# A change to a kernel

A Trainium2 kernel in raw Bass. Each change is traced through the code before it is run; then its result is given, and at the end why.

## The kernel

This version passes the check below. Parts that the changes do not touch are left out, as marked.

~~~python
from contextlib import ExitStack
import concourse.bass as bass
from concourse import mybir
P = 128
F32 = mybir.dt.float32
I32 = mybir.dt.int32
ALU = mybir.AluOpType
ACT = mybir.ActivationFunctionType
AX_X = mybir.AxisListType.X
DVE = mybir.EngineType.DVE
LN_EPS = 1e-5
RING = 16
HALF = RING // 2
FREED = 4
SPAN = 2 * RING
SELS = 8
SUMS = 4
GROUP = 7
ROUTED = 2
class Chain:
    def __init__(self, eng, sem):
        self.eng, self.sem, self.n, self.loop = eng, sem, 0, None
    def value(self):
        if self.loop is None:
            return self.n
        i, start, per = self.loop
        return i * per + self.n
    def __call__(self, ins):
        self.n += 1
        ins.then_inc(self.sem, 1)
        self.eng.wait_ge(self.sem, self.value())
    def enter(self, i, per):
        self.loop = (i, self.n, per)
    def leave(self, passes):
        _, start, per = self.loop
        assert self.n - start == per, (self.n - start, per)
        self.n, self.loop = start + per * passes, None
def gnn_moe(nc, x, src_rows, dst_rows, weight_rows, src_cols, dst_cols, weight_cols, epsilon,
            w1t, w2t, gnn_rows, g1t, beta1t, wr, br, ln_gt, ln_bt, expert_w1, expert_w2,
            expert_bias, consts, out):
    NODES, D = x.shape
    NT = NODES // P
    NG = NT // GROUP
    ET = src_rows.shape[0]
    STEPS = ET + NT - 1
    PASSES = STEPS // RING
    BORDER_PASSES = (NT - 1) // RING
    SPANS = ET // SPAN
    REST_PASSES = (ET - SPANS * SPAN) // RING
    HID = w1t.shape[1]
    DC, HC = D // P, HID // P
    E, _, FF = expert_w1.shape
    FC = FF // P
    SLOT_TILES = (ROUTED * NODES + E * (P - 1)) // P
    BOUND = 512
    assert ET % RING == 0 and (NT - 1) % RING == 0 and NG * GROUP == NT and D == 256 and FF == 1024
    x_scratch = nc.dram_tensor("normed_nodes", (NODES, D), F32, kind="Internal").ap()
    SLOT_W = D + 2
    slot_in = nc.dram_tensor("slot_inputs", (SLOT_TILES * P, SLOT_W), F32, kind="Internal").ap()
    with ExitStack() as ctx:
        def sb(name, shape, dt=F32):
            return ctx.enter_context(nc.sbuf_tensor(name, shape, dt))
        def sem(name):
            return ctx.enter_context(nc.semaphore(name))
        region_a = sb("region_a", [P, E * DC * FF])
        region_b = sb("region_b", [P, E * FC * D])
        agg = sb("agg", [P, NT * D])
        const = sb("const", [P, 4 * P + 2])
        ident, before, iota, ones = (const[:, n * P:(n + 1) * P] for n in range(4))
        bank = [ctx.enter_context(nc.psum_tensor(f"bank{n}", [P, BOUND], F32)) for n in range(8)]
        xn = region_a[:, 0:NT * D]
        used = [0]
        def carve(n, dt=F32):
            at = used[0]
            used[0] += n
            assert used[0] <= E * FC * D
            view = region_b[:, at:at + n]
            return view if dt is F32 else view.bitcast(dt)
# ... lines 79 to 94 left out
        empty_slot = sb("empty_slot", [P, SLOT_W])
        ln_eps = sb("ln_eps", [P, 1])
        COLS = STEPS + RING
        src_sb, lo_sb = carve(COLS, I32), carve(COLS, I32)
        rel_sb, wgt_sb, dstf = carve(COLS), carve(COLS), carve(ET)
        dst_sb = carve(ET, I32)
        gathered = carve(RING * D).rearrange("p (r d) -> p r d", r=RING)
        select = carve(SELS * P).rearrange("p (r d) -> p r d", r=SELS)
        staged = carve(2 * RING, I32)
        border = carve(5 * P)
        border_rows = carve(3 * P)
        border_at = carve(1, I32)
        stats = carve(GROUP * 6)
        moments = carve(GROUP * 2)
        rstd = carve(GROUP)
        at = NT * D
        views = []
        for width in (HID, HID, D, D, D, D, D, D, 6, 2, 1):
# ... lines 113 to 116 left out
        used[0] = 0
        scores, onehot0, onehot1, both, work, running, other = (carve(NT * E) for _ in range(7))
        per_token = [carve(NT) for _ in range(4)]
        ahead = [carve(E) for _ in range(5)]
        ends = carve(P * E)
        expert_f = carve(P)
        row_stage = carve(GROUP * ROUTED * SLOT_W).rearrange("p (k c d) -> p k c d", k=GROUP, c=ROUTED)
        token_ids = carve(NT, I32)
        place_stage = carve(GROUP * ROUTED, I32)
        used_agg = [0]
# ... lines 127 to 134 left out
        bias = carve_agg(2 * (FF + D)).rearrange("p (r d) -> p r d", r=2)
# ... lines 136 to 139 left out
        w2_all = region_b
        s_const = sem("const_loaded")
        s_edges = sem("edges_loaded")
        s_x = sem("x_loaded")
        s_dve = sem("dve_step")
        s_sqrt_in = sem("variance_ready")
        s_sqrt = sem("deviation_ready")
        s_xn = sem("normed_ready")
        s_xn_stored = sem("normed_stored")
        s_dstf = sem("dst_float_ready")
        s_bcast = sem("first_dst_spread")
# ... lines 151 to 155 left out
        s_staged = sem("indices_staged")
        s_gather = [sem(f"gathered{n}") for n in range(RING)]
        s_select = sem("selection_ready")
        s_partial = sem("partial_sum_ready")
        s_added = sem("partial_sum_added")
        s_claimed = sem("slots_claimed")
        s_param = sem("parameters_loaded")
        s_zero = sem("zero_tile_ready")
        s_cleared = sem("slots_cleared")
        s_xg = sem("x_tile_loaded")
        s_x1 = sem("x1_ready")
        s_node = sem("node_layer_step")
        s_x1_stored = sem("x1_stored")
# ... lines 169 to 175 left out
        s_wait = sem("pool_waited")
        s_settle = sem("dve_settled")
        s_weights = sem("expert_weights_loaded")
        s_xin = [sem(f"slot_rows_loaded{r}") for r in range(2)]
        s_bias = [sem(f"bias_loaded{r}") for r in range(2)]
        s_xt, s_xs, s_f1, s_hb, s_ht, s_ge, s_f2, s_ys = (sem(n) for n in (
            "slot_rows_turned", "slot_rows_scaled", "up_ready", "up_biased", "up_turned", "gelu_ready", "down_ready", "down_biased"))
# ... lines 183 to 187 left out
        def group_rows(dram, g):
            return dram[bass.ds(g * (GROUP * P), GROUP * P), :].rearrange("(t p) d -> p t d", p=P)
        def tiled(view):
            return view.rearrange("p (t d) -> p t d", d=D)
        PER_TILE = 13
        LOOKED = 2
        PAIRS = (SLOT_TILES - LOOKED) // 2
        @block.sync
        def _(sp):
            for src, dst in ((dst_cols, dst_sb), (src_cols, src_sb[:, NT - 1:STEPS]), (weight_cols, wgt_sb[:, NT - 1:STEPS])):
                sp.dma_start(dst, src).then_inc(s_edges, 16)
            sp.dma_start(const[:, :], consts).then_inc(s_const, 16)
            sp.dma_start(tiled(xn), x.rearrange("(t p) d -> p t d", p=P)).then_inc(s_x, 16)
            for g in range(NG):
                sp.wait_ge(s_xn, g + 1)
                sp.dma_start(group_rows(x_scratch, g), tiled(xn[:, g * GROUP * D:(g + 1) * GROUP * D])).then_inc(s_xn_stored, 16)
            params = ((w1_sb[:, :].rearrange("p (c n) -> p c n", c=DC), w1t.rearrange("(c p) n -> p c n", p=P)),
                      (w2_sb[:, :].rearrange("p (c n) -> p c n", c=HC), w2t.rearrange("(c p) n -> p c n", p=P)),
# ... lines 206 to 208 left out
                      (eps_col, epsilon.to_broadcast([P, 1])))
            for dst, src in params:
                sp.dma_start(dst, src).then_inc(s_param, 16)
            sp.wait_ge(s_zero, 3)
            sp.dma_start(slot_in.rearrange("(t p) d -> p t d", p=P),
                         empty_slot[:, :].rearrange("p (t d) -> p t d", t=1).to_broadcast([P, SLOT_TILES, SLOT_W])).then_inc(s_cleared, 16)
            sp.dma_start(out[NODES:NODES + P, :], empty_slot[:, 0:D]).then_inc(s_cleared, 16)
            def node_rows(dram, t):
                return dram[bass.ds(t * P, P), :]
            sp.dma_start(x_tile, node_rows(x, 0)).then_inc(s_xg, 16)
            with sp.Fori(0, NT - 1) as t:
                sp.wait_ge(s_x1, t + 1)
                sp.dma_start(node_rows(out, t), x_tile).then_inc(s_x1_stored, 16)
                sp.wait_ge(s_x1_stored, t * 16 + 16)
                sp.wait_ge(s_y, t + 1)
                sp.dma_start(x_tile, node_rows(x, t + 1)).then_inc(s_xg, 16)
            sp.wait_ge(s_x1, NT)
            sp.dma_start(node_rows(out, NT - 1), x_tile).then_inc(s_x1_stored, 16)
            sp.wait_ge(s_routed, 1)
            for e in range(E):
                sp.dma_start(w1_all[:, e * DC * FF:(e + 1) * DC * FF].rearrange("p (c n) -> p c n", c=DC),
                             expert_w1[e].rearrange("(c p) n -> p c n", p=P)).then_inc(s_weights, 16)
            for k in range(GROUP):
                sp.wait_ge(s_sent[k], 16 * ROUTED * NG)
            sp.wait_ge(s_x1_stored, 16 * NT)
            for e in range(E):
                sp.dma_start(w2_all[:, e * FC * D:(e + 1) * FC * D].rearrange("p (c n) -> p c n", c=FC),
                             expert_w2[e].rearrange("(c p) n -> p c n", p=P)).then_inc(s_weights, 16)
            def load_rows(j, r):
                sp.dma_start(x_in[:, r, :], slot_in[bass.ds(j * P, P), 0:D]).then_inc(s_xin[r], 16)
            def load_meta(j, r):
                sp.dma_start(meta[:, r, :], slot_in[bass.ds(j * P, P), D:SLOT_W]).then_inc(s_meta[r], 16)
            def load_bias(j, r):
                e = sp.value_load(tile_expert[0:1, bass.ds(j, 1)], min_val=0, max_val=E - 1)
                sp.dma_start(bias[:, r, :], expert_bias[bass.ds(e, 1), :].to_broadcast([P, FF + D])).then_inc(s_bias[r], 16)
            AHEAD = 2 * LOOKED
            def slot_tile(j, r, m):
                load_more = not isinstance(j, int) or j + AHEAD < SLOT_TILES
                if load_more:
                    sp.wait_ge(s_xt, j + LOOKED + 1)
                    load_rows(j + AHEAD, r)
                more = load_more or j + LOOKED < SLOT_TILES
                if more:
                    sp.wait_ge(s_ys, j + 2)
                    load_bias(j + LOOKED, r)
                sp.wait_ge(s_y_added[r], m * 16 + 16)
                if more:
                    load_meta(j + LOOKED, r)
                    sp.sem_inc(s_y_free, 1)
            for j in range(LOOKED):
                load_rows(j, j)
                load_meta(j, j)
                load_bias(j, j)
            for j in range(LOOKED):
                sp.wait_ge(s_xt, j + 1)
                load_rows(j + LOOKED, j)
            SP_PAIRS = (SLOT_TILES - AHEAD) // 2
# ... lines 266 to 270 left out
            for r in range(2):
                sp.wait_ge(s_y_added[r], 16 * ((SLOT_TILES + 1 - r) // 2))
        @block.scalar
        def _(act):
            for g in range(NG):
                act.wait_ge(s_sqrt_in, g + 1)
                nc.scalar.activation(rstd[:, :], moments[:, 1::2], ACT.Sqrt).then_inc(s_sqrt, 1)
            act.wait_ge(s_param, 160)
            act.wait_ge(s_zero, 2)
            def deviation(t, n):
                act.wait_ge(s_var, t * 4 + n + 1)
                nc.scalar.activation(n_rstd, n_moments[:, 1:2], ACT.Sqrt, bias=ln_eps[:, :]).then_inc(s_dev, 1)
            def node_tile(t):
                act.wait_ge(s_h0t, t + 1)
                nc.scalar.copy(h0t, bank[4][:, 0:D]).then_inc(s_h0c, 1)
                deviation(t, 0)
                act.wait_ge(s_z1t, t + 1)
                for c in range(HC):
                    ins = nc.scalar.activation(act1t[:, c * P:(c + 1) * P], bank[6][:, c * P:(c + 1) * P], ACT.Relu,
                                               bias=beta1_col[:, c:c + 1], scale=g1_col[:, c:c + 1])
                ins.then_inc(s_a1, 1)
                deviation(t, 1)
                deviation(t, 2)
                act.wait_ge(s_yt, t + 1)
                nc.scalar.copy(yt, bank[4][:, 0:D]).then_inc(s_yc, 1)
                deviation(t, 3)
            act.wait_ge(s_plan, 1)
            with act.Fori(0, NT) as t:
                node_tile(t)
            act.wait_ge(s_shift, 1)
            nc.scalar.activation(scores, work, ACT.Exp).then_inc(s_exp, 1)
            def slot_tile(j):
                for half in range(2):
                    act.wait_ge(s_ht, j * 2 + half + 1)
                    nc.scalar.activation(hid_t[:, half * BOUND:(half + 1) * BOUND], bank[half][:, :], ACT.Gelu).then_inc(s_ge, 1)
            with act.Fori(0, PAIRS) as i:
                for r in range(2):
                    slot_tile(i * 2 + r)
            for j in range(2 * PAIRS, SLOT_TILES):
                slot_tile(j)
        @block.gpsimd
        def _(pool):
            nc.gpsimd.memset(empty_slot[:, 0:D + 1], 0.0).then_inc(s_zero, 1)
            nc.gpsimd.memset(ln_eps[:, :], LN_EPS).then_inc(s_zero, 1)
            pool.wait_ge(s_border_at, 1)
            for n, rows in enumerate((src_rows, dst_rows, weight_rows)):
                dst = border_rows[:, n * P:(n + 1) * P]
                pool.indirect_dma_start(dst[0:NT - 1, :] if n == 2 else dst[0:NT - 1, :].bitcast(I32), None, rows,
                                        bass.IndirectOffsetOnAxis(ap=border_at[0:NT - 1, :], axis=0)).then_inc(s_border_rows, 16)
            pool.wait_ge(s_xn_stored, 16 * NG)
            pool.wait_ge(s_plan, 1)
            with pool.Fori(0, PASSES // 2) as pair:
                for half in range(4):
                    i, first = pair * 2 + half // 2, half % 2 * HALF
                    now = staged[:, half * HALF:(half + 1) * HALF]
                    nc.gpsimd.tensor_copy(now, src_sb[:, bass.ds(i * RING + first, HALF)]).then_inc(s_staged, 1)
                    pool.wait_ge(s_staged, pair * 4 + half + 1)
                    for k in range(first, first + HALF):
                        if k % FREED == 0:
                            pool.wait_ge(s_partial, i * RING + k + FREED)
                            pool.sem_inc(s_wait, 1)
                        pool.indirect_dma_start(gathered[:, k, :], None, x_scratch,
                                                bass.IndirectOffsetOnAxis(ap=now[:, k - first:k - first + 1], axis=0)).then_inc(s_gather[k], 16)
            pool.wait_ge(s_cleared, 32)
            with pool.Fori(0, NG) as g:
                for k in range(GROUP):
                    pool.wait_ge(s_row, g * GROUP + k + 1)
                    pool.sem_inc(s_wait, 1)
                    for c in range(ROUTED):
                        at = place_stage[:, c * GROUP + k:c * GROUP + k + 1]
                        pool.indirect_dma_start(slot_in, bass.IndirectOffsetOnAxis(ap=at, axis=0), row_stage[:, k, c, :], None).then_inc(s_sent[k], 16)
            pool.wait_ge(s_x1_stored, 16 * NT)
            def add_outputs(j, r, m_last):
                if m_last is not None:
                    pool.wait_ge(s_y_added[1 - r], m_last * 16 + 16)
                pool.wait_ge(s_yw, j + 1)
                pool.sem_inc(s_wait, 1)
                pool.indirect_dma_start(out, bass.IndirectOffsetOnAxis(ap=meta[:, r, 1:2].bitcast(I32), axis=0), y_sb[:, r, :], None,
                                        compute_op=ALU.add).then_inc(s_y_added[r], 16)
            add_outputs(0, 0, None)
            with pool.Fori(0, (SLOT_TILES - 1) // 2) as i:
                add_outputs(i * 2 + 1, 1, i)
                add_outputs(i * 2 + 2, 0, i)
            if SLOT_TILES % 2 == 0:
                add_outputs(SLOT_TILES - 1, 1, (SLOT_TILES - 1) // 2)
        @block.tensor
        def _(pe):
# ... lines 358 to 360 left out
            CH = ET // 4
# ... lines 362 to 366 left out
            def turn(dst, src, chunks):
                for c in range(chunks):
                    ins = nc.tensor.transpose(dst[:, c * P:(c + 1) * P], src[:, c * P:(c + 1) * P], ident)
                return ins
            def product(dst, left, right, chunks, n):
                for c in range(chunks):
                    ins = nc.tensor.matmul(dst, left[:, c * P:(c + 1) * P], right[:, c * n:(c + 1) * n], start=(c == 0), stop=(c == chunks - 1))
                return ins
            def sum_step(i, k):
                pe.wait_ge(s_select, i * RING + k + 1)
                pe.wait_ge(s_gather[k], i * 16 + 16)
                pe.wait_ge(s_added, i * RING + k + 1)
                nc.tensor.matmul(bank[k % SUMS][:, 0:D], select[:, k % SELS, :], gathered[:, k, :], start=True, stop=True).then_inc(s_partial, 1)
            def node_tile(t):
                yield 4
                pe.wait_ge(s_h0, t + 1)
                turn(bank[4], h0, DC).then_inc(s_h0t, 1)
                for c in range(DC):
                    yield 2 - c
                    if c == 0:
                        pe.wait_ge(s_h0c, t + 1)
                    ins = nc.tensor.matmul(bank[5][:, 0:HID], h0t[:, c * P:(c + 1) * P], w1_sb[:, c * HID:(c + 1) * HID], start=(c == 0), stop=(c == DC - 1))
                ins.then_inc(s_m1, 1)
                yield 5
                pe.wait_ge(s_z1, t + 1)
                turn(bank[6], hidden, HC).then_inc(s_z1t, 1)
                yield 2
                for c in range(HC):
                    yield 1
                    if c == 0:
                        pe.wait_ge(s_a1, t + 1)
                    ins = nc.tensor.matmul(bank[7][:, 0:D], act1t[:, c * P:(c + 1) * P], w2_sb[:, c * D:(c + 1) * D], start=(c == 0), stop=(c == HC - 1))
                ins.then_inc(s_m2, 1)
                yield 9
                pe.wait_ge(s_y, t + 1)
                turn(bank[4], normed, DC).then_inc(s_yt, 1)
                yield 2
                pe.wait_ge(s_yc, t + 1)
                for c in range(DC):
                    ins = nc.tensor.matmul(bank[5][:, 0:E], yt[:, c * P:(c + 1) * P], wr_sb[:, c * E:(c + 1) * E], start=(c == 0), stop=(c == DC - 1))
                ins.then_inc(s_lg, 1)
            pe.wait_ge(s_param, 160)
            with pe.Fori(0, BORDER_PASSES) as i:
                for k in range(RING):
                    sum_step(i, k)
            tiles_done = pe.alloc_register("tiles_done_pe")
            pe.reg_mov(tiles_done, 0)
            with pe.Fori(0, SPANS) as i:
                complete = pe.value_load(lo_sb[0:1, bass.ds(i * SPAN + (NT - 1), 1)], min_val=0, max_val=NT)
# ... lines 416 to 431 left out
            with pe.Fori(PASSES - REST_PASSES, PASSES) as i:
                for k in range(RING):
                    sum_step(i, k)
            with pe.Fori(0, NT):
                with pe.If_lt(tiles_done, NT):
                    for _ in node_tile(pe.snap(tiles_done, min_val=0, max_val=NT - 1)):
                        pass
                    pe.reg_add(tiles_done, tiles_done, 1)
            pe.wait_ge(s_both, 1)
            nc.tensor.matmul(bank[0][:, 0:NT * E], before, both, start=True, stop=True).then_inc(s_count, 1)
            nc.tensor.matmul(bank[1][:, 0:NT * E], ones, both, start=True, stop=True).then_inc(s_count, 1)
            pe.wait_ge(s_weights, 32 * E)
            def turn_rows(j, r, m):
                pe.wait_ge(s_xin[r], m * 16 + 16)
                for c in range(DC):
                    ins = nc.tensor.transpose(bank[4][:, c * P:(c + 1) * P], x_in[:, r, c * P:(c + 1) * P], ident)
                ins.then_inc(s_xt, 1)
            def up(j, r, e):
                pe.wait_ge(s_xs, j + 1)
                for half in range(2):
                    for c in range(DC):
                        w = w1_all[:, bass.ds(e * (DC * FF) + (c * FF + half * BOUND), BOUND)]
                        ins = nc.tensor.matmul(bank[2 + half][:, :], xt[:, r, c * P:(c + 1) * P], w, start=(c == 0), stop=(c == DC - 1))
                    ins.then_inc(s_f1, 1)
            def turn_hidden(j):
                for half in range(2):
                    pe.wait_ge(s_hb, j * 2 + half + 1)
                    for c in range(4):
                        at = half * BOUND + c * P
                        ins = nc.tensor.transpose(bank[half][:, c * P:(c + 1) * P], hid[:, at:at + P], ident)
                    ins.then_inc(s_ht, 1)
# ... lines 463 to 470 left out
            turn_rows(0, 0, 0)
            up(0, 0, e0)
            turn_rows(1, 1, 0)
            def slot_tile(j, r, m, e, e_next):
                turn_hidden(j)
                if e_next is not None:
                    up(j + 1, 1 - r, e_next)
                if m is not None:
                    turn_rows(j + 2, r, m + 1)
                pe.wait_ge(s_ys, j + 1)
                down(j, e)
# ... lines 482 to 489 left out
        def _(dve):
            chain = Chain(dve, s_dve)
            GE = NT * E
            dve.wait_ge(s_edges, 48)
            dve.tensor_copy(dstf, dst_sb).then_inc(s_dstf, 1)
            dve.memset(src_sb[:, STEPS:COLS], 0)
            dve.memset(agg[:, :], 0.0)
            CH = ET // 4
            for n in range(4):
                dve.wait_ge(s_bcast, n + 1)
                chain(dve.tensor_copy(lo_sb[:, NT - 1 + n * CH:NT - 1 + (n + 1) * CH], bank[n][:, 0:CH]))
            chain(dve.tensor_scalar(lo_sb[:, NT - 1:STEPS], lo_sb[:, NT - 1:STEPS], 7, None, ALU.arith_shift_right))
            lo_f = gathered[:, 0:7, :].rearrange("p r d -> p (r d)")[:, 0:ET]
            chain(dve.tensor_copy(lo_f, lo_sb[:, NT - 1:STEPS]))
            chain(dve.scalar_tensor_tensor(out=rel_sb[:, NT - 1:STEPS], in0=lo_f, scalar=-128.0, in1=dstf, op0=ALU.mult, op1=ALU.add))
            junk = gathered[:, 7:14, :].rearrange("p r d -> p (r d)")[0:NT - 1, 0:ET]
            cnt, base, dead = (border[0:NT - 1, 3 * P + n:3 * P + n + 1] for n in range(3))
            dve.wait_ge(s_const, 16)
            dve.tensor_scalar(empty_slot[:, D + 1:D + 2].bitcast(I32), const[:, 4 * P + 1:4 * P + 2], float(NODES), None, ALU.add).then_inc(s_zero, 1)
            border_of = const[0:NT - 1, 4 * P:4 * P + 1]
            chain(dve.tensor_scalar(junk, lo_f[0:NT - 1, :], border_of, None, ALU.is_lt))
            chain(dve.tensor_reduce(cnt, junk, AX_X, ALU.add))
            dve.tensor_scalar(dead, cnt, 0.5, 65536.0, ALU.is_lt, ALU.mult)
            dve.tensor_scalar(border_at[0:NT - 1, :], cnt, -1.0, 0.0, ALU.add, ALU.max).then_inc(s_border_at, 1)
            dve.wait_ge(s_border_rows, 48)
            chain(dve.tensor_scalar(base, border_of, -128.0, None, ALU.mult))
            dve.tensor_copy(border[0:NT - 1, 0:P], border_rows[0:NT - 1, 0:P].bitcast(I32))
            dve.tensor_copy(border[0:NT - 1, 2 * P:3 * P], border_rows[0:NT - 1, 2 * P:3 * P])
            chain(dve.tensor_scalar(base, base, dead, None, ALU.add))
            dve.tensor_scalar(border[0:NT - 1, P:2 * P], border_rows[0:NT - 1, P:2 * P].bitcast(I32), base, None, ALU.add).then_inc(s_border_in, 1)
            dve.wait_ge(s_border_t, 3)
            dve.memset(rel_sb[:, STEPS:COLS], 0.0)
            dve.memset(wgt_sb[:, STEPS:COLS], 0.0)
            dve.tensor_scalar(lo_sb[:, 0:NT - 1], iota[:, 0:NT - 1], 1.0, None, ALU.add)
            dve.tensor_copy(src_sb[:, 0:NT - 1], bank[4][:, 0:NT - 1])
            dve.tensor_copy(rel_sb[:, 0:NT - 1], bank[5][:, 0:NT - 1])
            chain(dve.tensor_copy(wgt_sb[:, 0:NT - 1], bank[6][:, 0:NT - 1]))
            dve.sem_inc(s_added, SUMS)
            dve.wait_ge(s_x, 16)
            for g in range(NG):
                for k in range(GROUP):
                    t = g * GROUP + k
                    ins = dve.bn_stats(stats[:, k * 6:k * 6 + 6], xn[:, t * D:(t + 1) * D])
                chain(ins)
                for k in range(GROUP):
                    ins = dve.bn_aggr(moments[:, 2 * k:2 * k + 2], stats[:, k * 6:k * 6 + 6])
                chain(ins)
                dve.tensor_scalar(moments[:, 1::2], moments[:, 1::2], LN_EPS, None, ALU.add).then_inc(s_sqrt_in, 1)
                dve.wait_ge(s_sqrt, g + 1)
                chain(dve.reciprocal(rstd[:, :], rstd[:, :]))
                for k in range(GROUP):
                    t = g * GROUP + k
                    ins = dve.tensor_scalar(xn[:, t * D:(t + 1) * D], xn[:, t * D:(t + 1) * D], moments[:, 2 * k:2 * k + 1],
                                            rstd[:, k:k + 1], ALU.subtract, ALU.mult)
                ins.then_inc(s_xn, 1)
            dve.sem_inc(s_plan, 1)
            def build_select(n, k):
                dve.tensor_scalar(select[:, k % SELS, :], iota, rel_sb[:, bass.ds(n, 1)], wgt_sb[:, bass.ds(n, 1)],
                                  ALU.is_equal, ALU.mult).then_inc(s_select, 1)
            for n in range(SELS - 1):
                build_select(n, n)
            def sum_step(i, k, tile):
                dve.wait_ge(s_partial, i * RING + k + RING)
                build_select(i * RING + k + SELS - 1, k + SELS - 1)
                dve.wait_ge(s_added, i * RING + k + SUMS)
                dve.wait_ge(s_partial, i * RING + k + RING + 1)
                rows = agg[:, bass.ds(tile * D, D)]
                dve.tensor_tensor(rows, rows, bank[k % SUMS][:, 0:D], ALU.add).then_inc(s_added, 1)
            def node_tile(t):
                own = Chain(dve, s_node)
                own.enter(t, PER_TILE)
                def moments_of(view):
                    own(dve.bn_stats(n_stats, view))
                    dve.sem_inc(s_settle, 1)
                    dve.bn_aggr(n_moments, n_stats).then_inc(s_var, 1)
                def normalise(dst, src, n):
                    dve.wait_ge(s_dev, t * 4 + n + 1)
                    own(dve.reciprocal(n_rstd, n_rstd))
                    return dve.tensor_scalar(dst, src, n_moments[:, 0:1], n_rstd, ALU.subtract, ALU.mult)
                yield 1
                cols = bass.ds(t * D, D)
                dve.scalar_tensor_tensor(out=h0, in0=xn[:, cols], scalar=eps_col, in1=agg[:, cols], op0=ALU.mult, op1=ALU.add).then_inc(s_h0, 1)
                yield 5
                dve.wait_ge(s_m1, t + 1)
                own(dve.tensor_tensor(hidden, bank[5][:, 0:HID], b1_row, ALU.add))
                yield 1
                moments_of(hidden)
                yield 2
                normalise(hidden, hidden, 0).then_inc(s_z1, 1)
                yield 8
                dve.wait_ge(s_m2, t + 1)
                own(dve.tensor_tensor(second, bank[7][:, 0:D], b2_row, ALU.add))
                moments_of(second)
                yield 2
                own(normalise(second, second, 1))
                own(dve.tensor_tensor(second, second, g2_row, ALU.mult))
                yield 1
                own(dve.tensor_tensor(second, second, beta2_row, ALU.add))
                dve.wait_ge(s_xg, t * 16 + 16)
                dve.scalar_tensor_tensor(out=x_tile, in0=second, scalar=0.0, in1=x_tile, op0=ALU.max, op1=ALU.add).then_inc(s_x1, 1)
                yield 1
                dve.wait_ge(s_x1, t + 1)
                moments_of(x_tile)
                yield 2
                normalise(normed, x_tile, 2).then_inc(s_y, 1)
                yield 1
                dve.wait_ge(s_y, t + 1)
                moments_of(normed)
                yield 2
                normalise(agg[:, cols], normed, 3)
                yield 2
                dve.wait_ge(s_lg, t + 1)
                dve.tensor_tensor(logits[:, bass.ds(t * E, E)], bank[5][:, 0:E], br_row, ALU.add).then_inc(s_lt, 1)
                assert own.n == PER_TILE, own.n
            def tiles_of(i):
                return nc.values_load_multi_w_load_instructions(
                    lo_sb[0:1, bass.ds(i * RING, RING)], engines=[DVE], min_val=0, max_val=NT - 1,
                    skip_runtime_bounds_check_because="node numbers are below the padded count")[1]
            dve.wait_ge(s_param, 160)
            with dve.Fori(0, BORDER_PASSES) as i:
                tiles = tiles_of(i)
                for k in range(RING):
                    sum_step(i, k, tiles[k])
            tiles_done = dve.alloc_register("tiles_done_dve")
            dve.reg_mov(tiles_done, 0)
            with dve.Fori(0, SPANS) as i:
                tiles = first_tiles = tiles_of(i * 2 + BORDER_PASSES)
# ... lines 617 to 637 left out
            with dve.Fori(PASSES - REST_PASSES, PASSES) as i:
                tiles = tiles_of(i)
                for k in range(RING):
                    sum_step(i, k, tiles[k])
            dve.wait_ge(s_added, SUMS + STEPS)
            with dve.Fori(0, NT):
                with dve.If_lt(tiles_done, NT):
                    for _ in node_tile(dve.snap(tiles_done, min_val=0, max_val=NT - 1)):
                        pass
                    dve.reg_add(tiles_done, tiles_done, 1)
            dve.wait_ge(s_lt, NT)
            def te(view):
                return view.rearrange("p (t e) -> p t e", e=E)
            def over_experts(per_tok):
                return per_tok.rearrange("p (t e) -> p t e", e=1).to_broadcast([P, NT, E])
            def over_tokens(per_e):
                return per_e.rearrange("p (t e) -> p t e", t=1).to_broadcast([P, NT, E])
# ... lines 655 to 715 left out
            def stage_rows(g, first):
                for k in range(GROUP):
                    if not first:
                        dve.wait_ge(s_sent[k], g * (16 * ROUTED))
                    dve.tensor_copy(place_stage.rearrange("p (c k) -> p c k", c=ROUTED)[:, :, k:k + 1],
                                    place[:, :].rearrange("p (c t) -> p c t", c=ROUTED)[:, :, bass.ds(g * GROUP + k, 1)])
                    dve.tensor_copy(row_stage[:, k, :, D:D + 1], share[:, :].rearrange("p (c t) -> p c t", c=ROUTED)[:, :, bass.ds(g * GROUP + k, 1)])
                    for c in range(ROUTED):
                        dve.tensor_copy(row_stage[:, k, c, D + 1:D + 2].bitcast(I32), token_ids[:, bass.ds(g * GROUP + k, 1)])
                        ins = dve.tensor_copy(row_stage[:, k, c, 0:D], agg[:, bass.ds((g * GROUP + k) * D, D)])
                    ins.then_inc(s_row, 1)
            stage_rows(0, True)
            with dve.Fori(1, NG) as g:
                stage_rows(g, False)
            dve.wait_ge(s_weights, 32 * E)
            def scale_rows(j, r, e):
                dve.wait_ge(s_xt, j + 1)
                for c in range(DC):
                    at = bass.ds(e * DC + c, 1)
                    ins = dve.tensor_scalar(xt[:, r, c * P:(c + 1) * P], bank[4][:, c * P:(c + 1) * P], ln_g_col[:, at], ln_b_col[:, at], ALU.mult, ALU.add)
                ins.then_inc(s_xs, 1)
# ... lines 737 to 755 left out
            def slot_tile(j, r, m, m_next, e_after):
                if m_next is not None:
                    add_bias(j + 1, 1 - r, m_next)
                if e_after is not None:
                    scale_rows(j + 2, r, e_after)
                take_output(j, r, m)
# ... lines 762 to 768 left out
def kernel(**inputs):
# ... lines 770 to 773 left out
    N, D = inp["x"].shape
# ... lines 775 to 779 left out
    def rows(a, fill):
        b = np.full((tiles * P,), fill, a.dtype)
        b[:edges] = a
        return b.reshape(tiles, P)
    src, dst, wgt = rows(inp["src"], 0), rows(inp["dst"], nodes - 1), rows(inp["edge_weight"], 0)
    k = np.arange(P, dtype=np.float32)
    consts = np.concatenate([np.eye(P), k[:, None] < k[None, :], np.tile(k, (P, 1)), np.ones((P, P)), k[:, None] + 1, k[:, None]], axis=1).astype(np.float32)
    def tcol(a, w):
        return np.ascontiguousarray(a.reshape(-1, P).T)
# ... lines 789 to 803 left out
    args = [nc.dram_tensor(n, a.shape, mybir.dt.from_np(a.dtype), kind="ExternalInput").ap() for n, a in arrays.items()]
    out = nc.dram_tensor("out", (nodes + P, D), F32, kind="ExternalOutput").ap()
# ... lines 806 to 809 left out
~~~

## The check

Each version is built for the chip and then run in the instruction-level simulator with its race detector on. The run must end, and the outputs must be finite and agree with the reference within bounds. A version can fail by a data race, a semaphore race, a deadlock, NaN or inf, wrong values, a read of memory that it has not written, or a refusal by the build. The simulator fills memory that was never written with NaN and refuses most reads of bytes that still belong to an earlier tile. The race detector takes semaphore waits and drains, with what follows from them, as order. Queue order serves between TensorE's matmuls and transposes, except in the row-tile case below; on another engine it does not order a compute instruction's write after an earlier compute instruction's read, whatever the distance. It also counts as data races, when nothing orders them, two engines on one PSUM bank and 32-partition quadrant, reads included; two matmuls from different row tiles of one tiling mode into one bank and quadrant; and two Pool instructions in which different Q7 cores both read or both write the same 16 partitions, the cores being counted from each operand's start partition. A wait on an engine's compute instruction covers its earlier compute instructions. Most reads of SBUF or PSUM bytes last written under another tensor's name are refused, padding included.

## Change 1, to the kernel above

~~~diff
--- before.py
+++ after.py
@@ -10,7 +10,6 @@
 DVE = mybir.EngineType.DVE
 LN_EPS = 1e-5
 RING = 16
-HALF = RING // 2
 FREED = 4
 SPAN = 2 * RING
 SELS = 8
@@ -46,14 +45,17 @@
     PASSES = STEPS // RING
     BORDER_PASSES = (NT - 1) // RING
     SPANS = ET // SPAN
+    CLEARED = 7
+    LATE = 2
     REST_PASSES = (ET - SPANS * SPAN) // RING
+    TAIL_TILES = 3
     HID = w1t.shape[1]
     DC, HC = D // P, HID // P
     E, _, FF = expert_w1.shape
     FC = FF // P
     SLOT_TILES = (ROUTED * NODES + E * (P - 1)) // P
     BOUND = 512
-    assert ET % RING == 0 and (NT - 1) % RING == 0 and NG * GROUP == NT and D == 256 and FF == 1024
+    assert ET % RING == 0 and STEPS % (2 * SPAN) == 0 and (NT - 1) % RING == 0 and NG * GROUP == NT and SLOT_TILES % CLEARED == 0 and D == 256 and FF == 1024
     x_scratch = nc.dram_tensor("normed_nodes", (NODES, D), F32, kind="Internal").ap()
     SLOT_W = D + 2
     slot_in = nc.dram_tensor("slot_inputs", (SLOT_TILES * P, SLOT_W), F32, kind="Internal").ap()
@@ -100,13 +102,13 @@
         dst_sb = carve(ET, I32)
         gathered = carve(RING * D).rearrange("p (r d) -> p r d", r=RING)
         select = carve(SELS * P).rearrange("p (r d) -> p r d", r=SELS)
-        staged = carve(2 * RING, I32)
+        staged = carve(2 * SPAN, I32)
         border = carve(5 * P)
         border_rows = carve(3 * P)
         border_at = carve(1, I32)
         stats = carve(GROUP * 6)
         moments = carve(GROUP * 2)
-        rstd = carve(GROUP)
+        rstd, shift = carve(NT), carve(NT)
         at = NT * D
         views = []
         for width in (HID, HID, D, D, D, D, D, D, 6, 2, 1):
@@ -120,6 +122,7 @@
         ahead = [carve(E) for _ in range(5)]
         ends = carve(P * E)
         expert_f = carve(P)
+        used[0] = (E - LATE) * FC * D
         row_stage = carve(GROUP * ROUTED * SLOT_W).rearrange("p (k c d) -> p k c d", k=GROUP, c=ROUTED)
         token_ids = carve(NT, I32)
         place_stage = carve(GROUP * ROUTED, I32)
@@ -140,10 +143,13 @@
         w2_all = region_b
         s_const = sem("const_loaded")
         s_edges = sem("edges_loaded")
-        s_x = sem("x_loaded")
+        s_x = [sem(f"x_loaded{g}") for g in range(NG)]
+        s_dst = sem("destinations_loaded")
+        s_agg_clear = sem("sums_cleared")
         s_dve = sem("dve_step")
         s_sqrt_in = sem("variance_ready")
         s_sqrt = sem("deviation_ready")
+        s_scaling = sem("scale_and_shift_ready")
         s_xn = sem("normed_ready")
         s_xn_stored = sem("normed_stored")
         s_dstf = sem("dst_float_ready")
@@ -176,6 +182,7 @@
         s_wait = sem("pool_waited")
         s_settle = sem("dve_settled")
         s_weights = sem("expert_weights_loaded")
+        s_late_weights = sem("last_expert_weights_loaded")
         s_xin = [sem(f"slot_rows_loaded{r}") for r in range(2)]
         s_bias = [sem(f"bias_loaded{r}") for r in range(2)]
         s_xt, s_xs, s_f1, s_hb, s_ht, s_ge, s_f2, s_ys = (sem(n) for n in (
@@ -194,10 +201,16 @@
         PAIRS = (SLOT_TILES - LOOKED) // 2
         @block.sync
         def _(sp):
-            for src, dst in ((dst_cols, dst_sb), (src_cols, src_sb[:, NT - 1:STEPS]), (weight_cols, wgt_sb[:, NT - 1:STEPS])):
-                sp.dma_start(dst, src).then_inc(s_edges, 16)
+            def load_x(g):
+                sp.dma_start(tiled(xn[:, g * GROUP * D:(g + 1) * GROUP * D]), group_rows(x, g)).then_inc(s_x[g], 16)
+            load_x(0)
+            sp.dma_start(dst_sb, dst_cols).then_inc(s_dst, 16)
             sp.dma_start(const[:, :], consts).then_inc(s_const, 16)
-            sp.dma_start(tiled(xn), x.rearrange("(t p) d -> p t d", p=P)).then_inc(s_x, 16)
+            load_x(1)
+            for dst, src in ((src_sb, src_cols), (wgt_sb, weight_cols)):
+                sp.dma_start(dst[:, NT - 1:STEPS], src).then_inc(s_edges, 16)
+            for g in range(2, NG):
+                load_x(g)
             for g in range(NG):
                 sp.wait_ge(s_xn, g + 1)
                 sp.dma_start(group_rows(x_scratch, g), tiled(xn[:, g * GROUP * D:(g + 1) * GROUP * D])).then_inc(s_xn_stored, 16)
@@ -210,9 +223,11 @@
             for dst, src in params:
                 sp.dma_start(dst, src).then_inc(s_param, 16)
             sp.wait_ge(s_zero, 3)
-            sp.dma_start(slot_in.rearrange("(t p) d -> p t d", p=P),
-                         empty_slot[:, :].rearrange("p (t d) -> p t d", t=1).to_broadcast([P, SLOT_TILES, SLOT_W])).then_inc(s_cleared, 16)
             sp.dma_start(out[NODES:NODES + P, :], empty_slot[:, 0:D]).then_inc(s_cleared, 16)
+            with sp.Fori(0, SLOT_TILES // CLEARED) as n:
+                sp.wait_ge(s_cleared, n * 16 + 16)
+                sp.dma_start(slot_in[bass.ds(n * (CLEARED * P), CLEARED * P), :].rearrange("(t p) d -> p t d", p=P),
+                             empty_slot[:, :].rearrange("p (t d) -> p t d", t=1).to_broadcast([P, CLEARED, SLOT_W])).then_inc(s_cleared, 16)
             def node_rows(dram, t):
                 return dram[bass.ds(t * P, P), :]
             sp.dma_start(x_tile, node_rows(x, 0)).then_inc(s_xg, 16)
@@ -225,15 +240,17 @@
             sp.wait_ge(s_x1, NT)
             sp.dma_start(node_rows(out, NT - 1), x_tile).then_inc(s_x1_stored, 16)
             sp.wait_ge(s_routed, 1)
+            sp.wait_ge(s_x1_stored, 16 * NT)
             for e in range(E):
                 sp.dma_start(w1_all[:, e * DC * FF:(e + 1) * DC * FF].rearrange("p (c n) -> p c n", c=DC),
                              expert_w1[e].rearrange("(c p) n -> p c n", p=P)).then_inc(s_weights, 16)
+            def load_w2(e, sem):
+                sp.dma_start(w2_all[:, e * FC * D:(e + 1) * FC * D].rearrange("p (c n) -> p c n", c=FC),
+                             expert_w2[e].rearrange("(c p) n -> p c n", p=P)).then_inc(sem, 16)
+            for e in range(E - LATE):
+                load_w2(e, s_weights)
             for k in range(GROUP):
                 sp.wait_ge(s_sent[k], 16 * ROUTED * NG)
-            sp.wait_ge(s_x1_stored, 16 * NT)
-            for e in range(E):
-                sp.dma_start(w2_all[:, e * FC * D:(e + 1) * FC * D].rearrange("p (c n) -> p c n", c=FC),
-                             expert_w2[e].rearrange("(c p) n -> p c n", p=P)).then_inc(s_weights, 16)
             def load_rows(j, r):
                 sp.dma_start(x_in[:, r, :], slot_in[bass.ds(j * P, P), 0:D]).then_inc(s_xin[r], 16)
             def load_meta(j, r):
@@ -259,6 +276,8 @@
                 load_rows(j, j)
                 load_meta(j, j)
                 load_bias(j, j)
+            for e in range(E - LATE, E):
+                load_w2(e, s_late_weights)
             for j in range(LOOKED):
                 sp.wait_ge(s_xt, j + 1)
                 load_rows(j + LOOKED, j)
@@ -272,11 +291,17 @@
                 sp.wait_ge(s_y_added[r], 16 * ((SLOT_TILES + 1 - r) // 2))
         @block.scalar
         def _(act):
+            act.wait_ge(s_zero, 3)
             for g in range(NG):
+                of_group = slice(g * GROUP, (g + 1) * GROUP)
                 act.wait_ge(s_sqrt_in, g + 1)
-                nc.scalar.activation(rstd[:, :], moments[:, 1::2], ACT.Sqrt).then_inc(s_sqrt, 1)
+                nc.scalar.activation(rstd[:, of_group], moments[:, 1::2], ACT.Sqrt, bias=ln_eps[:, :]).then_inc(s_sqrt, 1)
+                act.wait_ge(s_scaling, g + 1)
+                for t in range(g * GROUP, (g + 1) * GROUP):
+                    rows = xn[:, t * D:(t + 1) * D]
+                    ins = nc.scalar.activation(rows, rows, ACT.Identity, bias=shift[:, t:t + 1], scale=rstd[:, t:t + 1])
+                ins.then_inc(s_xn, 1)
             act.wait_ge(s_param, 160)
-            act.wait_ge(s_zero, 2)
             def deviation(t, n):
                 act.wait_ge(s_var, t * 4 + n + 1)
                 nc.scalar.activation(n_rstd, n_moments[:, 1:2], ACT.Sqrt, bias=ln_eps[:, :]).then_inc(s_dev, 1)
@@ -312,6 +337,7 @@
         def _(pool):
             nc.gpsimd.memset(empty_slot[:, 0:D + 1], 0.0).then_inc(s_zero, 1)
             nc.gpsimd.memset(ln_eps[:, :], LN_EPS).then_inc(s_zero, 1)
+            nc.gpsimd.memset(agg[:, :], 0.0).then_inc(s_agg_clear, 1)
             pool.wait_ge(s_border_at, 1)
             for n, rows in enumerate((src_rows, dst_rows, weight_rows)):
                 dst = border_rows[:, n * P:(n + 1) * P]
@@ -319,19 +345,18 @@
                                         bass.IndirectOffsetOnAxis(ap=border_at[0:NT - 1, :], axis=0)).then_inc(s_border_rows, 16)
             pool.wait_ge(s_xn_stored, 16 * NG)
             pool.wait_ge(s_plan, 1)
-            with pool.Fori(0, PASSES // 2) as pair:
-                for half in range(4):
-                    i, first = pair * 2 + half // 2, half % 2 * HALF
-                    now = staged[:, half * HALF:(half + 1) * HALF]
-                    nc.gpsimd.tensor_copy(now, src_sb[:, bass.ds(i * RING + first, HALF)]).then_inc(s_staged, 1)
-                    pool.wait_ge(s_staged, pair * 4 + half + 1)
-                    for k in range(first, first + HALF):
-                        if k % FREED == 0:
-                            pool.wait_ge(s_partial, i * RING + k + FREED)
+            with pool.Fori(0, STEPS // (2 * SPAN)) as i:
+                for half in range(2):
+                    now = staged[:, half * SPAN:(half + 1) * SPAN]
+                    nc.gpsimd.tensor_copy(now, src_sb[:, bass.ds(i * (2 * SPAN) + half * SPAN, SPAN)]).then_inc(s_staged, 1)
+                    pool.wait_ge(s_staged, i * 2 + half + 1)
+                    for n in range(SPAN):
+                        if n % FREED == 0:
+                            pool.wait_ge(s_partial, i * (2 * SPAN) + (half * SPAN + n + FREED))
                             pool.sem_inc(s_wait, 1)
-                        pool.indirect_dma_start(gathered[:, k, :], None, x_scratch,
-                                                bass.IndirectOffsetOnAxis(ap=now[:, k - first:k - first + 1], axis=0)).then_inc(s_gather[k], 16)
-            pool.wait_ge(s_cleared, 32)
+                        pool.indirect_dma_start(gathered[:, n % RING, :], None, x_scratch,
+                                                bass.IndirectOffsetOnAxis(ap=now[:, n:n + 1], axis=0)).then_inc(s_gather[n % RING], 16)
+            pool.wait_ge(s_cleared, 16 * (1 + SLOT_TILES // CLEARED))
             with pool.Fori(0, NG) as g:
                 for k in range(GROUP):
                     pool.wait_ge(s_row, g * GROUP + k + 1)
@@ -405,10 +430,10 @@
                 for c in range(DC):
                     ins = nc.tensor.matmul(bank[5][:, 0:E], yt[:, c * P:(c + 1) * P], wr_sb[:, c * E:(c + 1) * E], start=(c == 0), stop=(c == DC - 1))
                 ins.then_inc(s_lg, 1)
-            pe.wait_ge(s_param, 160)
             with pe.Fori(0, BORDER_PASSES) as i:
                 for k in range(RING):
                     sum_step(i, k)
+            pe.wait_ge(s_param, 160)
             tiles_done = pe.alloc_register("tiles_done_pe")
             pe.reg_mov(tiles_done, 0)
             with pe.Fori(0, SPANS) as i:
@@ -432,15 +457,19 @@
             with pe.Fori(PASSES - REST_PASSES, PASSES) as i:
                 for k in range(RING):
                     sum_step(i, k)
-            with pe.Fori(0, NT):
-                with pe.If_lt(tiles_done, NT):
-                    for _ in node_tile(pe.snap(tiles_done, min_val=0, max_val=NT - 1)):
-                        pass
-                    pe.reg_add(tiles_done, tiles_done, 1)
+            def rest_of_tiles(first, end):
+                with pe.Fori(first, end):
+                    with pe.If_lt(tiles_done, NT):
+                        for _ in node_tile(pe.snap(tiles_done, min_val=0, max_val=NT - 1)):
+                            pass
+                        pe.reg_add(tiles_done, tiles_done, 1)
+            rest_of_tiles(0, TAIL_TILES)
+            with pe.If_lt(tiles_done, NT):
+                rest_of_tiles(TAIL_TILES, NT)
             pe.wait_ge(s_both, 1)
             nc.tensor.matmul(bank[0][:, 0:NT * E], before, both, start=True, stop=True).then_inc(s_count, 1)
             nc.tensor.matmul(bank[1][:, 0:NT * E], ones, both, start=True, stop=True).then_inc(s_count, 1)
-            pe.wait_ge(s_weights, 32 * E)
+            pe.wait_ge(s_weights, 16 * (2 * E - LATE))
             def turn_rows(j, r, m):
                 pe.wait_ge(s_xin[r], m * 16 + 16)
                 for c in range(DC):
@@ -471,6 +500,7 @@
             turn_rows(0, 0, 0)
             up(0, 0, e0)
             turn_rows(1, 1, 0)
+            pe.wait_ge(s_late_weights, 16 * LATE)
             def slot_tile(j, r, m, e, e_next):
                 turn_hidden(j)
                 if e_next is not None:
@@ -490,18 +520,37 @@
         def _(dve):
             chain = Chain(dve, s_dve)
             GE = NT * E
-            dve.wait_ge(s_edges, 48)
+            def norm_group(g):
+                dve.wait_ge(s_x[g], 16)
+                for k in range(GROUP):
+                    t = g * GROUP + k
+                    ins = dve.bn_stats(stats[:, k * 6:k * 6 + 6], xn[:, t * D:(t + 1) * D])
+                chain(ins)
+                for k in range(GROUP):
+                    ins = dve.bn_aggr(moments[:, 2 * k:2 * k + 2], stats[:, k * 6:k * 6 + 6])
+                ins.then_inc(s_sqrt_in, 1)
+            def scale_and_shift(g):
+                of_group = slice(g * GROUP, (g + 1) * GROUP)
+                dve.wait_ge(s_sqrt, g + 1)
+                chain(dve.reciprocal(rstd[:, of_group], rstd[:, of_group]))
+                dve.scalar_tensor_tensor(out=shift[:, of_group], in0=moments[:, 0::2], scalar=-1.0, in1=rstd[:, of_group],
+                                         op0=ALU.mult, op1=ALU.mult).then_inc(s_scaling, 1)
+            norm_group(0)
+            dve.wait_ge(s_dst, 16)
             dve.tensor_copy(dstf, dst_sb).then_inc(s_dstf, 1)
+            scale_and_shift(0)
+            norm_group(1)
             dve.memset(src_sb[:, STEPS:COLS], 0)
-            dve.memset(agg[:, :], 0.0)
+            scale_and_shift(1)
             CH = ET // 4
             for n in range(4):
                 dve.wait_ge(s_bcast, n + 1)
-                chain(dve.tensor_copy(lo_sb[:, NT - 1 + n * CH:NT - 1 + (n + 1) * CH], bank[n][:, 0:CH]))
+                ins = dve.tensor_copy(lo_sb[:, NT - 1 + n * CH:NT - 1 + (n + 1) * CH], bank[n][:, 0:CH])
+            chain(ins)
             chain(dve.tensor_scalar(lo_sb[:, NT - 1:STEPS], lo_sb[:, NT - 1:STEPS], 7, None, ALU.arith_shift_right))
             lo_f = gathered[:, 0:7, :].rearrange("p r d -> p (r d)")[:, 0:ET]
             chain(dve.tensor_copy(lo_f, lo_sb[:, NT - 1:STEPS]))
-            chain(dve.scalar_tensor_tensor(out=rel_sb[:, NT - 1:STEPS], in0=lo_f, scalar=-128.0, in1=dstf, op0=ALU.mult, op1=ALU.add))
+            dve.scalar_tensor_tensor(out=rel_sb[:, NT - 1:STEPS], in0=lo_f, scalar=-128.0, in1=dstf, op0=ALU.mult, op1=ALU.add)
             junk = gathered[:, 7:14, :].rearrange("p r d -> p (r d)")[0:NT - 1, 0:ET]
             cnt, base, dead = (border[0:NT - 1, 3 * P + n:3 * P + n + 1] for n in range(3))
             dve.wait_ge(s_const, 16)
@@ -511,13 +560,20 @@
             chain(dve.tensor_reduce(cnt, junk, AX_X, ALU.add))
             dve.tensor_scalar(dead, cnt, 0.5, 65536.0, ALU.is_lt, ALU.mult)
             dve.tensor_scalar(border_at[0:NT - 1, :], cnt, -1.0, 0.0, ALU.add, ALU.max).then_inc(s_border_at, 1)
+            for g in (2, 3):
+                norm_group(g)
+                scale_and_shift(g)
             dve.wait_ge(s_border_rows, 48)
             chain(dve.tensor_scalar(base, border_of, -128.0, None, ALU.mult))
             dve.tensor_copy(border[0:NT - 1, 0:P], border_rows[0:NT - 1, 0:P].bitcast(I32))
             dve.tensor_copy(border[0:NT - 1, 2 * P:3 * P], border_rows[0:NT - 1, 2 * P:3 * P])
             chain(dve.tensor_scalar(base, base, dead, None, ALU.add))
             dve.tensor_scalar(border[0:NT - 1, P:2 * P], border_rows[0:NT - 1, P:2 * P].bitcast(I32), base, None, ALU.add).then_inc(s_border_in, 1)
+            for g in (4, 5, 6):
+                norm_group(g)
+                scale_and_shift(g)
             dve.wait_ge(s_border_t, 3)
+            dve.wait_ge(s_edges, 32)
             dve.memset(rel_sb[:, STEPS:COLS], 0.0)
             dve.memset(wgt_sb[:, STEPS:COLS], 0.0)
             dve.tensor_scalar(lo_sb[:, 0:NT - 1], iota[:, 0:NT - 1], 1.0, None, ALU.add)
@@ -525,24 +581,8 @@
             dve.tensor_copy(rel_sb[:, 0:NT - 1], bank[5][:, 0:NT - 1])
             chain(dve.tensor_copy(wgt_sb[:, 0:NT - 1], bank[6][:, 0:NT - 1]))
             dve.sem_inc(s_added, SUMS)
-            dve.wait_ge(s_x, 16)
-            for g in range(NG):
-                for k in range(GROUP):
-                    t = g * GROUP + k
-                    ins = dve.bn_stats(stats[:, k * 6:k * 6 + 6], xn[:, t * D:(t + 1) * D])
-                chain(ins)
-                for k in range(GROUP):
-                    ins = dve.bn_aggr(moments[:, 2 * k:2 * k + 2], stats[:, k * 6:k * 6 + 6])
-                chain(ins)
-                dve.tensor_scalar(moments[:, 1::2], moments[:, 1::2], LN_EPS, None, ALU.add).then_inc(s_sqrt_in, 1)
-                dve.wait_ge(s_sqrt, g + 1)
-                chain(dve.reciprocal(rstd[:, :], rstd[:, :]))
-                for k in range(GROUP):
-                    t = g * GROUP + k
-                    ins = dve.tensor_scalar(xn[:, t * D:(t + 1) * D], xn[:, t * D:(t + 1) * D], moments[:, 2 * k:2 * k + 1],
-                                            rstd[:, k:k + 1], ALU.subtract, ALU.mult)
-                ins.then_inc(s_xn, 1)
             dve.sem_inc(s_plan, 1)
+            dve.wait_ge(s_agg_clear, 1)
             def build_select(n, k):
                 dve.tensor_scalar(select[:, k % SELS, :], iota, rel_sb[:, bass.ds(n, 1)], wgt_sb[:, bass.ds(n, 1)],
                                   ALU.is_equal, ALU.mult).then_inc(s_select, 1)
@@ -605,11 +645,11 @@
                 return nc.values_load_multi_w_load_instructions(
                     lo_sb[0:1, bass.ds(i * RING, RING)], engines=[DVE], min_val=0, max_val=NT - 1,
                     skip_runtime_bounds_check_because="node numbers are below the padded count")[1]
-            dve.wait_ge(s_param, 160)
             with dve.Fori(0, BORDER_PASSES) as i:
                 tiles = tiles_of(i)
                 for k in range(RING):
                     sum_step(i, k, tiles[k])
+            dve.wait_ge(s_param, 160)
             tiles_done = dve.alloc_register("tiles_done_dve")
             dve.reg_mov(tiles_done, 0)
             with dve.Fori(0, SPANS) as i:
@@ -640,11 +680,15 @@
                 for k in range(RING):
                     sum_step(i, k, tiles[k])
             dve.wait_ge(s_added, SUMS + STEPS)
-            with dve.Fori(0, NT):
-                with dve.If_lt(tiles_done, NT):
-                    for _ in node_tile(dve.snap(tiles_done, min_val=0, max_val=NT - 1)):
-                        pass
-                    dve.reg_add(tiles_done, tiles_done, 1)
+            def rest_of_tiles(first, end):
+                with dve.Fori(first, end):
+                    with dve.If_lt(tiles_done, NT):
+                        for _ in node_tile(dve.snap(tiles_done, min_val=0, max_val=NT - 1)):
+                            pass
+                        dve.reg_add(tiles_done, tiles_done, 1)
+            rest_of_tiles(0, TAIL_TILES)
+            with dve.If_lt(tiles_done, NT):
+                rest_of_tiles(TAIL_TILES, NT)
             dve.wait_ge(s_lt, NT)
             def te(view):
                 return view.rearrange("p (t e) -> p t e", e=E)
@@ -727,7 +771,6 @@
             stage_rows(0, True)
             with dve.Fori(1, NG) as g:
                 stage_rows(g, False)
-            dve.wait_ge(s_weights, 32 * E)
             def scale_rows(j, r, e):
                 dve.wait_ge(s_xt, j + 1)
                 for c in range(DC):
~~~

### Trace

1. The diff, hunk by hunk.
- Constants: `HALF` goes; `CLEARED = 7`, `LATE = 2`, `TAIL_TILES = 3` and stricter asserts come in.
- Carves: `staged` grows to 64 columns, `rstd` to NT, `shift` is new; `row_stage`, `token_ids` and `place_stage` move to column (E-LATE)*FC*D of `region_b`.
- Semaphores: `s_x` per group, `s_dst`, `s_agg_clear`, `s_scaling`, `s_late_weights`.
- SP: x loads by group, edge loads split, `slot_in` cleared in a loop, w2 loads split into early and late.
- ACT: start wait becomes `s_zero` 3; Sqrt takes `bias=ln_eps`; ACT now applies scale and shift to `xn`.
- Pool: clears `agg`; gathers go in 64-step passes; new `s_cleared` target.
- PE: the `s_param` wait moves and the weight wait is split; tail tiles are split.
- DVE: normalisation is interleaved with edge preparation; `agg` memset removed; `s_param`, `s_weights` waits moved or removed.

2. Sizes. DVE names groups 0, 1, (2, 3) and (4, 5, 6), so NG = 7 fits: NT = 49, NT-1 = 48, BORDER_PASSES = 3. With E = 8, SLOT_TILES = (12544 + 1016)//128 = 105 = 15*7, which meets the new assert. E is not printed, but this value is consistent. `region_b` then has 8*8*256 = 16384 columns.

3. Does the moved carve fit? It starts at 6*8*256 = 12288. `row_stage` takes 7*2*258 = 3612, reaching 15900; `token_ids` 49 and `place_stage` 14 reach 15963, under 16384. The early w2 loads end at column 12288, so they do not touch those rows. The growth in the first carve is 64-32 + 49-7 + 49 = 123 columns inside an already allocated region.

4. x loads. `load_x(0)` fills `xn` columns 0..1791 and raises `s_x[0]` to 16. DVE's `norm_group(0)` opens with `dve.wait_ge(s_x[g], 16)`. Each semaphore carries one DMA, so 16 means that the whole group has landed. The seven `bn_stats` are followed by `chain(ins)`, which covers all seven; the seven `bn_aggr` write `moments`, and the last raises `s_sqrt_in` to 1. Reads and writes are ordered here.

5. Next on DVE: `dve.wait_ge(s_dst, 16)`, met by SP's second DMA, then `dve.tensor_copy(dstf, dst_sb).then_inc(s_dstf, 1)`. Then `scale_and_shift(0)`, whose first line is `dve.wait_ge(s_sqrt, g + 1)`, that is `s_sqrt >= 1`. DVE stops there until ACT's first Sqrt.

6. ACT from its start: `act.wait_ge(s_zero, 3)`, only then `act.wait_ge(s_sqrt_in, 1)` and the Sqrt that raises `s_sqrt`. Who raises `s_zero`? Pool: `memset(empty_slot[:, 0:D + 1], 0.0).then_inc(s_zero, 1)` and `memset(ln_eps[:, :], LN_EPS).then_inc(s_zero, 1)`, making 2. The third printed increment is DVE's `dve.tensor_scalar(empty_slot[:, D + 1:D + 2].bitcast(I32), ...).then_inc(s_zero, 1)`.

7. Where does that DVE instruction stand relative to the wait of step 5? The order in the changed DVE block is: `norm_group(0)`, `dstf` copy, `scale_and_shift(0)`, `norm_group(1)`, memset of `src_sb`, `scale_and_shift(1)`, the four `s_bcast` copies, the shift, `lo_f`, `rel_sb`, `dve.wait_ge(s_const, 16)`, then the `empty_slot` write. No hunk moves that write; it is context just after a printed hunk. DVE must pass `s_sqrt >= 1` and `s_sqrt >= 2` before reaching it. ACT cannot produce even the first before `s_zero` is 3. The count stands at 2.

8. Could a left-out line raise `s_zero`? SP waits `sp.wait_ge(s_zero, 3)` before it reads all of `empty_slot`, including column D+1, which only the DVE instruction writes. The printed three account exactly for the 3. The left-out ranges are untouched by the diff, and the left-out PE lines before the sums include the spreading of destinations. None is likely to add the missing one.

9. Was there no such ring before? The old ACT ran the NG Sqrt instructions with no `s_zero` wait at all and placed `act.wait_ge(s_zero, 2)` after `s_param`. The old DVE wrote `empty_slot` before its normalisation loop. Both halves have changed: the wait moved in front of the Sqrt, and the first two DVE waits on Sqrt moved in front of the increment. The ring is DVE `s_sqrt` -> ACT `s_zero` -> DVE `empty_slot` write behind the first wait.

10. What happens on the other engines meanwhile? SP finishes its x and edge loads and stops at `sp.wait_ge(s_xn, 1)`. Pool clears `agg`, then stops at `pool.wait_ge(s_border_at, 1)`, also set later on DVE. PE can use `s_dstf` and spread destinations, then waits for later DVE work. Nobody else raises `s_sqrt` or `s_zero`.

11. Can a race be met before the stop? Pool's memset of `agg` touches no buffer in use by the running DMAs or by DVE; `agg` stays unread until `dve.wait_ge(s_agg_clear, 1)` stands in front of it. Parameter loads come after `s_xn` and never start. DVE reads only `xn` group 0, `stats` and `dst_sb`, each behind its own wait. PE writes banks 0..3 while DVE has not reached its bank reads. Nothing is unordered among what runs.

12. Remaining places, assuming progress. `moments` reuse: the `shift` instruction reads means, and the next `bn_aggr` overwrites them. `chain(ins)` on the intervening `bn_stats` waits on a later DVE instruction, which covers that read. ACT's in-place `xn` rewrite follows `s_scaling`, which follows the statistics. The scale and bias pointer columns are legal `[P, 1]` operands of an ACTIVATE computing func(scale*in + bias), as the Trainium skill's "ScalarE: Activation LUTs" states; shift = -mean*rstd is the right value.

13. Gather loop: at i = 0, n = 0 the wait is `s_partial >= 4`. The old k = 0 wait was also FREED = 4, so the initial credit is the same. At half = 1, n = 0 it is 36, matching old step 32. `staged` halves are refilled after 64 steps; the last 32 gathers of a half precede waits of the following half by up to 16 ring slots, so their offset reads are finished before reuse. `s_cleared` reaches 16*(1+15) = 256, one out-row DMA plus 15 clears, in agreement with the Pool wait. The late w2 loads come after the `s_sent` waits, and PE waits `16 * LATE` before `down`, whose body is left out.

14. Finding. The ring of steps 5 to 7 depends on no timing: the first `s_sqrt` wait on DVE and the first wait on ACT each need the other to go on. It comes near the start, ahead of every changed gather, sum or expert access. The forecast is a hang in which `s_zero` stays at 2, `s_sqrt` stays at 0 and `s_sqrt_in` stays at 1. The residual doubt is an unseen `s_zero` increment, which step 8 makes unlikely.

Verdict before the run: it deadlocks (chance of passing: 3 in 100).

### Result

The version deadlocked.

~~~text
DeadlockException: Deadlock detected!
simulate(): machine quiescent with 23 timeline(s) still parked — deadlock:
  core 0 I-2303: parked on SemWait { wait: SyncWait { sync_type: semaphore, id: 113, ant_name: Some("deviation_ready"), wait_mode: sem_ge_imm, wait_value: Some(1), wait_reg: None }, receive_overhead_ns: 7 }
  core 0 I-362: parked on SemWait { wait: SyncWait { sync_type: semaphore, id: 146, ant_name: Some("zero_tile_ready"), wait_mode: sem_ge_imm, wait_value: Some(3), wait_reg: None }, receive_overhead_ns: 4 }
  core 0 I-522: parked on SemWait { wait: SyncWait { sync_type: semaphore, id: 119, ant_name: Some("border_tile_known"), wait_mode: sem_ge_imm, wait_value: Some(1), wait_reg: None }, receive_overhead_ns: 8 }
[cut]
~~~

## Trying a fix

Steps 6 and 7 of the trace found this ring. Instruction I-362 is parked on `zero_tile_ready` at 3 and I-522 on `border_tile_known` at 1; the list is cut. A repair must let ACT wait only for Pool's two memsets, `ln_eps` included.

~~~diff
--- before.py
+++ after.py
@@ -292,5 +292,5 @@
         @block.scalar
         def _(act):
-            act.wait_ge(s_zero, 3)
+            act.wait_ge(s_zero, 2)
             for g in range(NG):
                 of_group = slice(g * GROUP, (g + 1) * GROUP)
~~~

Pool's two memsets alone reach 2, so the first Sqrt can run and DVE can go on to its `empty_slot` write. That third increment follows ACT's wait through `s_sqrt`, so it cannot stand in for the `ln_eps` memset. SP keeps its wait for 3. The remaining risk is a fault that the hang hid, likeliest in the early w2 loads over `region_b`, whose last readers partly stand in left-out lines. Chance of passing: 87 in 100.

The patched version passed the check.

The pass confirms that ACT's wait for 2 opens the ring, and that the rest of the change holds in the simulator; the patched version was not run on a chip. The patch cures the fault and gives up nothing of the change. In the sentence on the repair above the patch, "must" is too strong: moving DVE's `empty_slot` write, with its `s_const` wait, ahead of `scale_and_shift(0)` would also break the ring.

## Why change 1 failed

The rule comes from the code: an engine stopped at a wait cannot issue a later increment that another engine needs. In the passing kernel the DVE write stood before the normalisation loop, and ACT's first Sqrt had no `s_zero` wait. A chip would hang too: the Trainium skill's "Debugging Trainium Hangs" names unsatisfiable semaphore waits as a cause. Not run there.

The trace in hindsight. The forecast was right, by the real cause. Steps 6 and 7 decided it. Step 13 is false in "the last 32 gathers of a half": a half holds 32 gathers in all; the reuse is covered because the other half's n = 28 wait asks for 64 at i = 0, and with a credit of 16 that means 48 sums done. Step 8 rested on left-out lines by inference; the message, with a wait parked at 3, bears it out that no unseen increment completed the count. The credit itself is on left-out lines, inferred from DVE's `i * RING + k + RING + 1`. The patched version keeps the gather loop and the carves unchanged.

To carry over. When work is moved ahead on one engine, or a shared counting semaphore gains an earlier waiter, list every increment that makes up the awaited count and check that none stands behind a wait which that waiter must satisfy.
